# A change to a kernel

A Trainium2 kernel in Tile for eight cores. Each change is traced through the code before it is run; then its result is given, and at the end why.

## The inputs

From the reference program:

~~~python
kernel_name = 'mk_seq_preln_d1_jaxref_r4_332231'
_drawn_inputs = setup_float32
def setup_float32(seed: int=0):
    np.random.seed(seed)
    _w = jnp.asarray
    def _L0_attn_setup():
        import jax, jax.numpy as jnp
        import numpy as np
        B, S, QD = (2, 1024, 512)
        H, D = (32, 64)
        INNER = H * D
        key = jax.random.key(0)
        ks = jax.random.split(key, 6)
        scale = 1.0 / np.sqrt(QD)
        return {'hidden_states': jax.random.normal(ks[0], (B, S, QD), dtype=jnp.float32), 'Wq': jax.random.normal(ks[1], (QD, INNER), dtype=jnp.float32) * scale, 'Wk': jax.random.normal(ks[2], (QD, INNER), dtype=jnp.float32) * scale, 'Wv': jax.random.normal(ks[3], (QD, INNER), dtype=jnp.float32) * scale, 'Wo': jax.random.normal(ks[4], (INNER, QD), dtype=jnp.float32) * (1.0 / np.sqrt(INNER)), 'bo': jax.random.normal(ks[5], (QD,), dtype=jnp.float32) * 0.01}
    _L0_attn_in = _L0_attn_setup()
    def _L0_ffn_setup():
        import jax, jax.numpy as jnp
        import numpy as np
        E, TOP_K, D, H = (8, 2, 512, 352)
        B, S = (2, 512)
        key = jax.random.key(0)
        ks = jax.random.split(key, 8)
        x = jax.random.normal(ks[0], (B, S, D), dtype=jnp.float32)
        gate_w = jax.random.normal(ks[1], (E, D), dtype=jnp.float32) * (1.0 / np.sqrt(D))
        gate_b = jax.random.normal(ks[2], (E,), dtype=jnp.float32) * 0.01
        bias = jnp.zeros((E,), dtype=jnp.float32)
        w1 = jax.random.normal(ks[3], (E, H, D), dtype=jnp.float32) * (1.0 / np.sqrt(D))
        b1 = jax.random.normal(ks[4], (E, H), dtype=jnp.float32) * 0.01
        w2 = jax.random.normal(ks[5], (E, D, H), dtype=jnp.float32) * (1.0 / np.sqrt(H))
        b2 = jax.random.normal(ks[6], (E, D), dtype=jnp.float32) * 0.01
        return {'x': x, 'gate_w': gate_w, 'gate_b': gate_b, 'bias': bias, 'w1': w1, 'b1': b1, 'w2': w2, 'b2': b2}
    _L0_ffn_in = _L0_ffn_setup()
    _d = {'L0_attn_hidden_states': _L0_attn_in['hidden_states'], 'L0_attn_Wq': _L0_attn_in['Wq'], 'L0_attn_Wk': _L0_attn_in['Wk'], 'L0_attn_Wv': _L0_attn_in['Wv'], 'L0_attn_Wo': _L0_attn_in['Wo'], 'L0_attn_bo': _L0_attn_in['bo'], 'L0_ffn_gate_w': _L0_ffn_in['gate_w'], 'L0_ffn_gate_b': _L0_ffn_in['gate_b'], 'L0_ffn_bias': _L0_ffn_in['bias'], 'L0_ffn_w1': _L0_ffn_in['w1'], 'L0_ffn_b1': _L0_ffn_in['b1'], 'L0_ffn_w2': _L0_ffn_in['w2'], 'L0_ffn_b2': _L0_ffn_in['b2']}
    _x0 = _d['L0_attn_hidden_states']
    _d['L0_attn_hidden_states'] = jax.random.normal(jax.random.fold_in(jax.random.key(0), 1), (1, 2048, 512), dtype=_x0.dtype)
    del _x0
    return _d
def setup_float32(seed=0):
    import zlib
    import numpy as np
    out = dict(_drawn_inputs(seed))
    spreads = {'L0_ffn_bias': (0.0, 0.1)}
    factors = {'L0_ffn_b1': 8.0, 'L0_ffn_b2': 8.0}
    for name, (base, spread) in spreads.items():
        noise = np.random.default_rng([zlib.crc32(name.encode()), seed]).standard_normal(out[name].shape)
        drawn = base * np.exp(spread * noise) if base else spread * noise
        out[name] = jnp.asarray(drawn.astype(out[name].dtype))
    for name, factor in factors.items():
        out[name] = (out[name] * factor).astype(out[name].dtype)
    return out
def setup_inputs():
    return {k: jnp.asarray(v).astype(jnp.bfloat16) for k, v in setup_float32(0).items()}
~~~

## The kernel

This version passes the check below.

~~~python
from contextlib import ExitStack
from concourse import bass, mybir
from concourse.kernels.custom_comms.operand import get_peer_info
from concourse.libnrt import PhysicalAddress, logical_to_physical_core_id
F32 = mybir.dt.float32
BF16 = mybir.dt.bfloat16
U32 = mybir.dt.uint32
ALU = mybir.AluOpType
ACT = mybir.ActivationFunctionType
ENG = mybir.EngineType
CORES = ("core_a", "core_b", "hbm")
G = 2816
NT = 22
def first_of_chip(arm):
    rank = arm.logical % 8
    node = arm.node_id_4
    dst = PhysicalAddress.from_phys(logical_to_physical_core_id(arm.logical - rank, node), node)
    peer = get_peer_info(arm.pa, dst)
    mask, bits = 0, [b for b in range(16) if peer.peer_dma_mask >> b & 1][-8:]
    for b in bits:
        mask |= 1 << b
    assert len(bits) == 8
    return rank, dict(pid=peer.peer_pid, routing_id=peer.peer_routing_id, dma_engine_mask=mask)
def input_shard_spec():
    return {
        "L0_attn_hidden_states": (None, CORES, None),
        "L0_ffn_w1": (None, None, CORES),
        "L0_ffn_w2": (None, CORES, None),
    }
def kernel(tc, ins, outs):
    nc = tc.nc
    x_d = ins["L0_attn_hidden_states"]
    out_d = outs[0]
    def after(later, earlier, why):
        tc.add_manual_dep(later.ins, earlier.ins.name,
                          mybir.DependencyInfo(mybir.DependencyClass.Sync, mybir.DependencyReason.DATA), reason=why)
    def behind(later, earlier):
        tc.add_manual_dep(later.ins, earlier.ins.name,
                          mybir.DependencyInfo(mybir.DependencyClass.NoSync, mybir.DependencyReason.DATA),
                          reason="engine order")
    with ExitStack() as ctx:
        const = ctx.enter_context(tc.tile_pool(name="const", bufs=1))
        big = ctx.enter_context(tc.tile_pool(name="big", bufs=1))
        work = ctx.enter_context(tc.tile_pool(name="work", bufs=2))
        PS = bass.MemoryType.PSUM
        mm = ctx.enter_context(tc.tile_pool(name="mm", bufs=2, space=PS))
        nmp = ctx.enter_context(tc.tile_pool(name="nmp", bufs=2, space=PS))
        tpp = ctx.enter_context(tc.tile_pool(name="tpp", bufs=2, space=PS))
        dram = ctx.enter_context(tc.tile_pool(name="dram", bufs=1, space=bass.MemoryType.DRAM))
        ph1 = tc.alloc_tile_pool(name="ph1", bufs=1)
        kvr = [big.tile([128, 8, 65], BF16, name=f"kvr{g}") for g in range(2)]
        kvg = [big.tile([128, 8, 65], BF16, name=f"kvg{g}") for g in range(2)]
        w1a = big.tile([128, 4, G], BF16, name="w1a")
        w2a = big.tile([128, 8, NT, 64], BF16, name="w2a")
        OUT = ((0, 0, 512), (1, 0, 256), (1, 256, 256))
        og = [big.tile([128, 8, n], BF16, name=f"og{i}") for i, (_, _, n) in enumerate(OUT)]
        nc.scalar.preload_act_table_set("silu_and_others")
        warm = const.tile([128, 512], BF16, name="warm")
        warmed = nc.vector.memset(warm[:], 0.0)
        xs = [const.tile([128, 512], BF16, name=f"xs{t}") for t in range(2)]
        for t in range(2):
            nc.sync.dma_start(out=xs[t][:], in_=x_d[0, t * 128:(t + 1) * 128, :])
        w = {}
        def load_w2(e0, e1):
            for a in range(2):
                nc.sync.dma_start(out=w2s[64 * a:64 * a + 64, e0:e1, :],
                                  in_=ins["L0_ffn_w2"][4 * a + e0:4 * a + e1].rearrange("e d h -> d e h"))
        def load_w(nm, key, c, pool):
            tl = pool.tile([128, 4, 512], BF16, name=f"{nm}{c}")
            w[nm, c] = tl
            if c == 0 and pool is ph1:
                for k in (0, 2):
                    nc.sync.dma_start(
                        out=tl[:, k:k + 2, :],
                        in_=ins[key][k * 128:k * 128 + 256, 0:512].rearrange("(k p) n -> p k n", p=128))
                    if k == 0 and nm == "wk":
                        load_w2(0, 2)
                return None
            return nc.sync.dma_start(
                out=tl[:], in_=ins[key][:, c * 512:(c + 1) * 512].rearrange("(k p) n -> p k n", p=128))
        w1s = big.tile([128, 11, 2, 64], BF16, name="w1s")
        w2s = big.tile([128, 4, 352], BF16, name="w2s")
        load_w("wk", "L0_attn_Wk", 0, ph1)
        load_w("wv", "L0_attn_Wv", 0, ph1)
        last = None
        gw = const.tile([8, 512], BF16, name="gw")
        b1r = const.tile([128, 128], BF16, name="b1r")
        behind(nc.vector.memset(b1r[:], 0.0), warmed)
        bob = const.tile([128, 512], BF16, name="bob")
        gb2 = const.tile([128, 2, 8], BF16, name="gb2")
        for c in range(1, 4):
            load_w("wk", "L0_attn_Wk", c, ph1)
            if c == 1:
                load_w2(2, 4)
            if c == 2:
                for a in range(2):
                    nc.sync.dma_start(
                        out=w1s[:, :, a, :],
                        in_=ins["L0_ffn_w1"][4 * a:4 * a + 4].rearrange("e h d -> (e h) d").rearrange(
                            "(j p) d -> p j d", p=128))
            load_w("wv", "L0_attn_Wv", c, ph1)
            if c == 3:
                nc.sync.dma_start(out=gw[:], in_=ins["L0_ffn_gate_w"][:, :])
                nc.sync.dma_start(out=b1r[0:NT, :], in_=ins["L0_ffn_b1"][:, :].flatten().rearrange("(t p) -> t p", p=128))
                nc.sync.dma_start(out=bob[:], in_=ins["L0_attn_bo"][None, :].to_broadcast([128, 512]))
                nc.sync.dma_start(out=gb2[:, 0, :], in_=ins["L0_ffn_gate_b"][None, :].to_broadcast([128, 8]))
                nc.sync.dma_start(out=gb2[:, 1, :], in_=ins["L0_ffn_bias"][None, :].to_broadcast([128, 8]))
        for c in range(4):
            last = load_w("wq", "L0_attn_Wq", c, big)
        ident = const.tile([128, 128], BF16, name="ident")
        nc.gpsimd.memset(ident[:], 1.0)
        nc.gpsimd.affine_select(out=ident[:], in_=ident[:], pattern=[[1, 128]], base=0, channel_multiplier=-1,
                                compare_op=ALU.is_equal, fill=0.0)
        neghalf = const.tile([128, 1], F32, name="neghalf")
        nc.gpsimd.memset(neghalf[:], -0.5)
        half = const.tile([128, 1], F32, name="half")
        nc.gpsimd.memset(half[:], 0.5)
        def ln_stats(src):
            st = work.tile([128, 6], F32, name="st")
            mv = work.tile([128, 2], F32, name="mv")
            rs = work.tile([128, 2], F32, name="rs")
            nc.vector.bn_stats(out=st[:], in_=src)
            nc.vector.bn_aggr(out=mv[:], in_=st[:])
            nc.vector.tensor_scalar_add(rs[:, 1:2], mv[:, 1:2], 1e-5)
            nc.gpsimd.tensor_tensor(rs[:, 0:1], rs[:, 1:2], neghalf[:], ALU.pow)
            xc = work.tile([128, 4, 8, 16], F32, name="xc")
            nc.vector.tensor_scalar_sub(xc[:], src.rearrange("p (r k q) -> p k r q", r=8, k=4), mv[:, 0:1])
            return mv, rs, xc
        xnT = big.tile([128, 4, 256], BF16, name="xnT")
        xn = []
        rs1 = [const.tile([128, 1], F32, name=f"rs1{t}") for t in range(2)]
        clamp = [const.tile([128, 1], F32, name=f"clamp{t}") for t in range(2)]
        for t in range(2):
            junk = work.tile([128, 512], BF16, name="junk")
            mean = work.tile([128, 1], F32, name="mean")
            first = nc.vector.tensor_scalar(out=junk[:], in0=xs[t][:], scalar1=1.0 / 512, scalar2=None, op0=ALU.mult,
                                            op1=ALU.add, accum_out=mean[:])
            if t == 1:
                behind(first, centered)
            xn.append(work.tile([128, 512], BF16, name="xn"))
            centered = nc.vector.tensor_scalar_sub(xn[t][:], xs[t][:], mean[:, 0:1])
        vs, pows = [], []
        for t in range(2):
            st = work.tile([128, 6], F32, name="st")
            mv = work.tile([128, 2], F32, name="mv")
            behind(nc.vector.bn_stats(out=st[:], in_=xs[t][:]), centered)
            nc.vector.bn_aggr(out=mv[:], in_=st[:])
            vs.append(work.tile([128, 1], F32, name="v"))
            centered = nc.vector.tensor_scalar_add(vs[t][:], mv[:, 1:2], 1e-5)
            pows.append(nc.gpsimd.tensor_tensor(rs1[t][:], vs[t][:], neghalf[:], ALU.pow))
        for t in range(2):
            behind(nc.gpsimd.tensor_tensor(clamp[t][:], vs[t][:], half[:], ALU.pow), pows[1])
            nc.gpsimd.tensor_scalar_mul(clamp[t][:], clamp[t][:], 1e-6)
        K = [ph1.tile([128, 2048], BF16, name=f"K{t}") for t in range(2)]
        V = [ph1.tile([128, 16, 130], BF16, name=f"V{t}") for t in range(2)]
        for t in range(2):
            nc.gpsimd.memset(V[t][:].rearrange("p a (h e) -> p (a h) e", h=2)[:, :, 64:65], 1.0)
        sched = tc.manual_schedule(engines={ENG.PE})
        ctx.enter_context(sched)
        cc = ctx.enter_context(tc.collective(
            replica_groups=[list(range(8))],
            shared_outs=[kvr[0][:], kvr[1][:], kvg[0][:], kvg[1][:], w1a[:], w2a[:], *[o[:] for o in og]], sems=8))
        s_x0, s_x1, s_g1, s_w1, s_w2, *s_o = cc.sems
        ps = mm.tile([128, 512], F32, name="ps")
        for i in range(6):
            nc.tensor.matmul(ps[:], lhsT=warm[:, 0:128], rhs=warm[:], start=True, stop=True)
        def x_tr(t):
            tp = tpp.tile([128, 4, 128], BF16, name="tp")
            for k in range(4):
                nc.tensor.transpose(tp[:, k, :], xn[t][:, k * 128:(k + 1) * 128], ident[:])
            tok = slice(t * 128, t * 128 + 128)
            nc.scalar.copy(out=xnT[:, 0:2, tok], in_=tp[:, 0:2, :])
            return nc.scalar.copy(out=xnT[:, 2:4, tok], in_=tp[:, 2:4, :])
        pay = [big.tile([128, 8, 65], BF16, name=f"pay{g}") for g in range(2)]
        kvo = [big.tile([128, 65], BF16, name=f"kvo{g}") for g in range(2)]
        w2t = big.tile([128, NT, 64], BF16, name="w2t")
        w2sf = w2s[:].rearrange("p e h -> p (e h)")
        def proj_k(c):
            for t in range(2):
                if c < 2:
                    ps = nmp.tile([128, 512], F32, name="nm")
                else:
                    ps = mm.tile([128, 512], F32, name="ps")
                for k in range(4):
                    nc.tensor.matmul(ps[:], lhsT=xnT[:, k, t * 128:(t + 1) * 128], rhs=w["wk", c][:, k, :],
                                     start=k == 0, stop=k == 3)
                e = nc.scalar.activation(out=K[t][:, c * 512:(c + 1) * 512], in_=ps[:], func=ACT.Relu,
                                     scale=rs1[t][:, 0:1])
            return e
        def proj_v(c, gather=None):
            for t in range(2):
                ps = mm.tile([128, 512], F32, name="ps")
                for k in range(4):
                    nc.tensor.matmul(ps[:], lhsT=xnT[:, k, t * 128:(t + 1) * 128], rhs=w["wv", c][:, k, :],
                                     start=k == 0, stop=k == 3)
                e = nc.vector.tensor_scalar_mul(
                    V[t][:].rearrange("p a (h e) -> p (a h) e", h=2)[:, 8 * c:8 * c + 8, 0:64],
                    ps[:].rearrange("p (a e) -> p a e", a=8), rs1[t][:, 0:1])
                if gather is not None and t == 0:
                    n, _, red = gather(0)
                    behind(red, e)
                elif gather is not None:
                    behind(e, red)
            return gather and n
        def kvpairs(g):
            ps = nmp.tile([128, 2, 512], F32, name="nm")
            for c in range(2):
                for i in range(4):
                    p = 8 * g + 4 * c + i
                    for t in range(2):
                        for h in range(2):
                            nc.tensor.matmul(ps[64 * h:64 * h + 64, c, 65 * i:65 * i + 65],
                                             lhsT=K[t][:, p * 128 + 64 * h:p * 128 + 64 * h + 64],
                                             rhs=V[t][:, p, 65 * h:65 * h + 65], start=t == 0, stop=t == 1,
                                             tile_position=(0, 64 * h))
            nc.vector.tensor_copy(out=pay[g][:].rearrange("p (c a) e -> p c (a e)", c=2), in_=ps[:, :, 0:260])
        def kv_share(g):
            n = cc.remote_dma_broadcast_einops(kvr[g][:], pay[g][:], remote_sem=(s_x0, s_x1)[g],
                                               rearrange="R P S F -> S P R F")
            trig = cc.last_trigger
            if g:
                cc.wait_inc(s_x1, n_g0 + n, acquire=[kvg[0][:], kvr[1][:]])
            else:
                cc.wait_inc(s_x0, n, acquire=[kvr[0][:]])
            return trig
        def kv_gather(g):
            with nc.allow_low_precision("summed in fp32, then rounded to the matmul's bf16"):
                red = nc.vector.reduce_sum(out=kvo[g][:], in_=kvr[g][:].rearrange("p r c -> p c r"),
                                           axis=mybir.AxisListType.X)
            n = cc.remote_dma_broadcast_einops(kvg[g][:], kvo[g][:], remote_sem=(s_x1, s_g1)[g],
                                               repeat="R p c -> S p R c")
            last = cc.last_trigger
            if g:
                cc.wait_inc(s_g1, n, acquire=[kvg[1][:]])
            return n, last, red
        w1t = big.tile([128, 11, 128], BF16, name="w1t")
        HALVES = ((0, 6), (6, 11))
        W2_HALVES = ((0, 5), (5, 11))
        def w2_tr(b):
            lo, hi = W2_HALVES[b]
            if b:
                tp = tpp.tile([128, 6, 128], BF16, name="tp")
            else:
                tp = mm.tile([128, 6, 128], BF16, name="ps")
            for j in range(lo, hi):
                nc.tensor.transpose(tp[:, j - lo, :], w2sf[:, j * 128:(j + 1) * 128], ident[:])
            return tp
        def w2_copy(b, tp):
            lo, hi = W2_HALVES[b]
            return nc.scalar.copy(out=w2t[:].rearrange("p (a j) d -> p j a d", a=2)[:, lo:hi, :, :],
                           in_=tp[:, 0:hi - lo, :].rearrange("p j (a d) -> p j a d", a=2))
        def w1_tr(b):
            lo, hi = HALVES[b]
            tp = tpp.tile([128, 6, 128], BF16, name="tp")
            for j in range(lo, hi):
                nc.tensor.transpose(tp[:, j - lo, :], w1s[:, j, :, :].rearrange("p a d -> p (a d)"), ident[:])
            nc.vector.tensor_copy(out=w1t[:, lo:hi, :], in_=tp[:, 0:hi - lo, :])
        x_tr(0)
        last_x = x_tr(1)
        behind(w2_copy(0, w2_tr(0)), last_x)
        proj_k(0)
        proj_v(0)
        proj_k(1)
        proj_v(1)
        proj_k(2)
        kvpairs(0)
        share0 = kv_share(0)
        proj_v(2)
        proj_k(3)
        n_g0 = proj_v(3, kv_gather)
        n1 = 0
        def send_w1(kk, dep=None):
            a, k = divmod(kk, 4)
            n = cc.remote_dma_broadcast_einops(
                w1a[:, k, a * 1408:a * 1408 + 1408],
                w1t[16 * kk:16 * kk + 16, :, :].rearrange("p j c -> p (j c)"), remote_sem=s_w1,
                repeat="R p c -> S (R p) c")
            if dep is not None:
                after(cc.last_trigger, dep, "behind the loads")
            return n
        iota8 = const.tile([128, 8], F32, name="iota8")
        nc.gpsimd.iota(iota8[:], pattern=[[1, 8]], base=0, channel_multiplier=0, allow_small_or_imprecise_dtypes=True)
        xb = [const.tile([128, 512], F32, name=f"xb{t}") for t in range(2)]
        for t in range(2):
            behind(nc.gpsimd.tensor_add(xb[t][:], xs[t][:], bob[:]), share0)
        gb = const.tile([128, 8], F32, name="gb")
        nc.gpsimd.tensor_add(gb[:], gb2[:, 0, :], gb2[:, 1, :])
        gwp = const.tile([128, 4, 8, 16], BF16, name="gwp")
        nc.gpsimd.memset(gwp[:], 0.0)
        behind(nc.gpsimd.tensor_copy(out=gwp[0:8], in_=gw[:].rearrange("e (r k q) -> e k r q", r=8, k=4)), share0)
        cT = [const.tile([128, 128], BF16, name=f"cT{t}") for t in range(2)]
        cbl = [const.tile([128, 128], BF16, name=f"cbl{t}") for t in range(2)]
        for t in range(2):
            nc.gpsimd.memset(cbl[t][:], 0.0)
        gwT = const.tile([128, 4, 8], BF16, name="gwT")
        b1T = const.tile([128, NT], F32, name="b1T")
        def small_tr():
            tp = tpp.tile([128, 4 * 8 + NT], F32, name="tp")
            for k in range(4):
                nc.tensor.matmul(tp[:, 8 * k:8 * k + 8], lhsT=gwp[:, k, :, :].rearrange("e r q -> e (r q)"),
                                 rhs=ident[:, 0:8], start=True, stop=True)
            nc.tensor.matmul(tp[:, 32:32 + NT], lhsT=b1r[:], rhs=ident[:, 0:NT], start=True, stop=True)
            nc.vector.tensor_copy(out=gwT[:].rearrange("p a b -> p (a b)"), in_=tp[:, 0:32])
            nc.vector.tensor_copy(out=b1T[:], in_=tp[:, 32:32 + NT])
        qT = big.tile([128, 16, 256], BF16, name="qT")
        def qproj(j, between=lambda: None):
            ps = mm.tile([128, 2, 256], F32, name="ps")
            for i in range(2):
                if i:
                    between()
                p = 2 * j + i
                for k in range(4):
                    nc.tensor.matmul(ps[:, i, :], lhsT=w["wq", p // 4][:, k, (p % 4) * 128:(p % 4 + 1) * 128],
                                     rhs=xnT[:, k, :], start=k == 0, stop=k == 3)
            nc.scalar.activation(out=qT[:, 2 * j:2 * j + 2, :], in_=ps[:], func=ACT.Relu)
        qproj(0)
        kvpairs(1)
        ph1.release()
        ph2 = ctx.enter_context(tc.tile_pool(name="ph2", bufs=1, reuse_waits="tile"))
        wo = []
        for c in range(4):
            wo.append(big.tile([128, 4, 512], BF16, name=f"wo{c}"))
        def load_wo(c, dep=None):
            d = nc.sync.dma_start(
                out=wo[c][:],
                in_=ins["L0_attn_Wo"][c * 512:(c + 1) * 512, :].rearrange("(k p) n -> p k n", p=128))
            if dep is not None:
                after(d, dep, "behind the exchange")
            return d
        load_wo(0, kv_share(1))
        w1_tr(0)
        qproj(1)
        w1_tr(1)
        qproj(2)
        small_tr()
        n1 = send_w1(0)
        _, x2t, red = kv_gather(1)
        for c in range(1, 4):
            d = load_wo(c, x2t)
        for kk in range(1, 3):
            n1 += send_w1(kk)
        for kk in range(3, 8):
            n1 += send_w1(kk, d)
        cc.wait_inc(s_w1, n1, acquire=[w1a[:]])
        qproj(3)
        aT = [ph2.tile([128, 16, 128], BF16, name=f"aT{t}") for t in range(2)]
        aN = [ph2.tile([128, 16, 2, 64], BF16, name=f"aN{t}") for t in range(2)]
        def attn(*slots, first=None):
            ps = nmp.tile([128, 2, 512], F32, name="nm")
            i = 0
            for t, p0, n in slots:
                for p in range(p0, p0 + n):
                    for h in range(2):
                        nc.tensor.matmul(ps[:, h, 65 * i:65 * i + 65],
                                         lhsT=qT[64 * h:64 * h + 64, p, t * 128:(t + 1) * 128],
                                         rhs=kvg[p // 8][64 * h:64 * h + 64, p % 8, :], start=True, stop=True,
                                         tile_position=(64 * h, 0))
                    i += 1
            rc = work.tile([128, 2, 7], F32, name="rc")
            pv = ps[:, :, 0:65 * i].rearrange("p h (a e) -> p h a e", e=65)
            a = 0
            for t, p0, n in slots:
                e = nc.vector.tensor_scalar_max(rc[:, :, a:a + n], pv[:, :, a:a + n, 64], clamp[t][:, 0:1])
                a += n
            if first is not None:
                behind(e, first)
            nc.vector.reciprocal(rc[:, :, 0:i], rc[:, :, 0:i])
            a = 0
            for t, p0, n in slots:
                nc.vector.tensor_mul(aN[t][:, p0:p0 + n, :, :].rearrange("p a h e -> p h a e"),
                                     pv[:, :, a:a + n, 0:64],
                                     rc[:, :, a:a + n].unsqueeze(3).to_broadcast([128, 2, n, 64]))
                a += n
        def attn_tr(t, b):
            tp = tpp.tile([128, 8, 128], BF16, name="tp")
            for i in range(8):
                nc.tensor.transpose(tp[:, i, :], aN[t][:, b * 8 + i, :, :].rearrange("p h e -> p (h e)"), ident[:])
            for i, j in ((0, 2), (2, 4), (4, 8)):
                nc.scalar.copy(out=aT[t][:, b * 8 + i:b * 8 + j, :], in_=tp[:, i:j, :])
        x2 = [ph2.tile([128, 512], F32, name=f"x2{t}") for t in range(2)]
        xT = ph2.tile([128, 4, 2, 128], BF16, name="xT")
        xTl = ph2.tile([128, 4, 2, 128], BF16, name="xTl")
        cb = [ph2.tile([128, 8, 128], BF16, name=f"cb{t}") for t in range(2)]
        hs = ph2.tile([128, NT, 2, 128], BF16, name="hs")
        hw = ph2.tile([128, NT, 2, 128], BF16, name="hw")
        acc = {}
        def wo_mm(t, lo, hi):
            if lo == 0:
                acc[t] = mm.tile([128, 512], F32, name="ps")
            for p in range(lo, hi):
                nc.tensor.matmul(acc[t][:], lhsT=aT[t][:, p, :], rhs=wo[p // 4][:, p % 4, :],
                                 start=p == 0, stop=p == 15)
        hilo = {}
        gate = {}
        b2g = [[ph2.tile([128, 512], BF16, name=f"b2g{t}{j}") for j in range(2)] for t in range(2)]
        def ln2(t):
            nc.vector.tensor_add(x2[t][:], acc[t][:], xb[t][:])
            mv, rs, xc = ln_stats(x2[t][:])
            hi = work.tile([128, 4, 8, 16], BF16, name="hi")
            lo = work.tile([128, 4, 8, 16], BF16, name="lo")
            nc.vector.tensor_scalar_mul(hi[:], xc[:], rs[:, 0:1])
            nc.vector.scalar_tensor_tensor(out=lo[:], in0=xc[:], scalar=rs[:, 0:1], in1=hi[:], op0=ALU.mult,
                                           op1=ALU.subtract)
            hilo[t] = hi, lo
        def ln2_tr(t, which):
            src, dst = hilo[t][which], (xT, xTl)[which]
            tp = tpp.tile([128, 4, 128], BF16, name="tp")
            for k in range(4):
                nc.tensor.transpose(tp[:, k, :], src[:, k, :, :].rearrange("p r q -> p (r q)"), ident[:])
            if t == 0 and which == 0:
                nc.scalar.copy(out=dst[:, :, t, :], in_=tp[:])
            else:
                nc.vector.tensor_copy(out=dst[:, :, t, :], in_=tp[:])
        def score(t):
            sps = tpp.tile([128, 8], F32, name="tp")
            n = 0
            for src in (xT, xTl):
                for k in range(4):
                    nc.tensor.matmul(sps[:], lhsT=src[:, k, t, :], rhs=gwT[:, k, :], start=n == 0, stop=n == 7)
                    n += 1
            sc = work.tile([128, 8], F32, name="sc")
            nc.vector.tensor_add(sc[:], sps[:], gb[:])
            m8 = work.tile([128, 8], F32, name="m8")
            ix = work.tile([128, 8], U32, name="ix")
            ixf = work.tile([128, 2], F32, name="ixf")
            nc.vector.max(out=m8[:], in_=sc[:])
            df = work.tile([128, 1], F32, name="df")
            nc.vector.tensor_sub(df[:], m8[:, 0:1], m8[:, 1:2])
            nc.vector.max_index(out=ix[:], in_max=m8[:], in_values=sc[:])
            for j in range(2):
                nc.gpsimd.indirect_dma_start(b2g[t][j][:], None, ins["L0_ffn_b2"][:, :],
                                             bass.IndirectOffsetOnAxis(ap=ix[:, j:j + 1], axis=0))
            nc.vector.tensor_copy(out=ixf[:], in_=ix[:, 0:2])
            th = work.tile([128, 1], F32, name="th")
            nc.scalar.activation(out=th[:], in_=df[:], func=ACT.Tanh, scale=0.5)
            pp = work.tile([128, 2], F32, name="pp")
            nc.vector.tensor_scalar(out=pp[:, 0:1], in0=th[:], scalar1=0.5, scalar2=0.5, op0=ALU.mult, op1=ALU.add)
            nc.vector.tensor_scalar(out=pp[:, 1:2], in0=th[:], scalar1=-0.5, scalar2=0.5, op0=ALU.mult, op1=ALU.add)
            c1 = work.tile([128, 8], F32, name="c1")
            c2 = work.tile([128, 8], F32, name="c2")
            nc.vector.tensor_scalar(out=c1[:], in0=iota8[:], scalar1=ixf[:, 0:1], scalar2=pp[:, 0:1],
                                    op0=ALU.is_equal, op1=ALU.mult)
            nc.vector.tensor_scalar(out=c2[:], in0=iota8[:], scalar1=ixf[:, 1:2], scalar2=pp[:, 1:2],
                                    op0=ALU.is_equal, op1=ALU.mult)
            gate[t] = pp, nc.vector.tensor_add(cbl[t][:, 0:8], c1[:], c2[:])
        def add_b2(t, earlier):
            for j in range(2):
                behind(nc.vector.scalar_tensor_tensor(out=x2[t][:], in0=b2g[t][j][:], scalar=gate[t][0][:, j:j + 1],
                                                      in1=x2[t][:], op0=ALU.mult, op1=ALU.add), earlier)
        def comb_t(t):
            tp = tpp.tile([128, 128], BF16, name="tp")
            nc.tensor.transpose(tp[:], cbl[t][:], ident[:])
            nc.vector.tensor_copy(out=cT[t][:], in_=tp[:])
            cd = dram.tile([8, 128], BF16, name=f"cd{t}")
            nc.sync.dma_start(out=cd[:], in_=cT[t][0:8, :])
            nc.sync.dma_start(out=cb[t][:].rearrange("p e c -> p (e c)"),
                              in_=cd[:].rearrange("e c -> (e c)")[None, :].to_broadcast([128, 1024]))
        def s1(t, b):
            lo, hi = 4 * b, min(NT, 4 * b + 4)
            if b % 3 == 2:
                ps = nmp.tile([128, 4, 128], F32, name="nm")
            else:
                ps = mm.tile([128, 4, 128], F32, name="ps")
            for tt in range(lo, hi):
                for k in range(4):
                    nc.tensor.matmul(ps[:, tt - lo, :], lhsT=w1a[:, k, tt * 128:(tt + 1) * 128], rhs=xT[:, k, t, :],
                                     start=k == 0, stop=k == 3)
            for tt in range(lo, hi):
                nc.scalar.activation(out=hs[:, tt, t, :], in_=ps[:, tt - lo, :], func=ACT.Silu,
                                     bias=b1T[:, tt:tt + 1])
        def weigh(t):
            for tt in range(NT):
                e0, e1 = (tt * 128) // 352, (tt * 128 + 127) // 352
                last = nc.vector.tensor_mul(hw[:, tt, t, :], hs[:, tt, t, :], cb[t][:, e1, :])
                if e0 != e1:
                    a = e1 * 352 - tt * 128
                    last = nc.vector.tensor_mul(hw[0:a, tt, t, :], hs[0:a, tt, t, :], cb[t][0:a, e0, :])
            return last
        def s2(t, r0, r1):
            n = r1 - r0
            ps = nmp.tile([128, 2, 512], F32, name="nm")
            o = ps[:, 0, 0:64 * n]
            for tt in range(NT):
                nc.tensor.matmul(o.rearrange("p (r d) -> p r d", r=n), lhsT=hw[:, tt, t, :],
                                 rhs=w2a[:, r0:r1, tt, :], start=tt == 0, stop=tt == NT - 1)
            i = t + (t and r0 // 4)
            out = og[i][:, 0, 64 * r0 - OUT[i][1]:64 * r1 - OUT[i][1]]
            nc.vector.tensor_add(out, o, x2[t][:, 64 * r0:64 * r1])
        def emit(*pieces):
            for arm in tc.SwitchCoreId([ENG.Pool, ENG.SP], n=256):
                rank, route = first_of_chip(arm)
                for i, c0, c1 in pieces:
                    t, o0, n = OUT[i]
                    if rank:
                        cc.remote_dma(og[i][:, rank, c0:c1], og[i][:, 0, c0:c1], remote_sem=s_o[i], **route)
                    elif c1 == n:
                        cc.wait_inc(s_o[i], 56 * sum(p[0] == i for p in pieces), acquire=[og[i][:]])
                        nc.sync.dma_start(
                            out=out_d[0, :, o0:o0 + n].rearrange("(r t p) d -> t p r d", r=8, t=2)[t], in_=og[i][:])
        attn((0, 0, 6), first=red)
        attn((1, 0, 6))
        qproj(4)
        qproj(5)
        qproj(6, lambda: (attn((0, 6, 4)), attn((1, 6, 4))))
        qproj(7)
        attn_tr(0, 0)
        w2_copy(1, w2_tr(1))
        attn((0, 10, 6))
        attn((1, 10, 6))
        wo_mm(0, 0, 4)
        attn_tr(1, 0)
        n2 = cc.remote_dma_broadcast_einops(
            w2a[:].rearrange("p r a b -> p r (a b)"), w2t[:].rearrange("p a b -> p (a b)"), remote_sem=s_w2,
            repeat="R p c -> S p R c")
        cc.wait_inc(s_w2, n2, acquire=[w2a[:]])
        wo_mm(0, 4, 7)
        attn_tr(0, 1)
        attn_tr(1, 1)
        wo_mm(0, 7, 16)
        ln2(0)
        wo_mm(1, 0, 13)
        ln2_tr(0, 0)
        wo_mm(1, 13, 15)
        ln2_tr(0, 1)
        wo_mm(1, 15, 16)
        s1(0, 0)
        score(0)
        ln2(1)
        s1(0, 1)
        s1(0, 2)
        s1(0, 3)
        ln2_tr(1, 0)
        s1(0, 4)
        ln2_tr(1, 1)
        comb_t(0)
        s1(0, 5)
        score(1)
        s1(1, 0)
        s1(1, 1)
        s1(1, 2)
        comb_t(1)
        add_b2(0, gate[1][1])
        weigh(0)
        s1(1, 3)
        s1(1, 4)
        s1(1, 5)
        s2(0, 0, 4)
        s2(0, 4, 8)
        add_b2(1, weigh(1))
        s2(1, 0, 4)
        s2(1, 4, 7)
        s2(1, 7, 8)
        emit((0, 0, 256), (0, 256, 512), (1, 0, 256), (2, 0, 192), (2, 192, 256))
~~~

## The check

Each version is built for the chip and then run in the instruction-level simulator with its race detector on. The run must end, and the outputs must be finite and agree with the reference within bounds. A version can fail by a data race, a semaphore race, a deadlock, NaN or inf, wrong values, a read of memory that it has not written, or a refusal by the build. The simulator fills memory that was never written with NaN and refuses most reads of bytes that still belong to an earlier tile. Tile gives a tile its slot at its first write; tiles of one tag take their slots in the order in which the code first writes them, while other ready work may be reordered; a deadlock over slots is found when the kernel is built. The race detector takes semaphore waits and drains, with what follows from them, as order. Queue order serves between TensorE's matmuls and transposes, except in the row-tile case below; on another engine it does not order a compute instruction's write after an earlier compute instruction's read, whatever the distance. It also counts as data races, when nothing orders them, two engines on one PSUM bank and 32-partition quadrant, reads included; two matmuls from different row tiles of one tiling mode into one bank and quadrant; and two Pool instructions in which different Q7 cores both read or both write the same 16 partitions, the cores being counted from each operand's start partition. A wait on an engine's compute instruction covers its earlier compute instructions. Most reads of SBUF or PSUM bytes last written under another tensor's name are refused, padding included.

## Change 1, to the kernel above

~~~diff
--- before.py
+++ after.py
@@ -49,7 +49,8 @@
         dram = ctx.enter_context(tc.tile_pool(name="dram", bufs=1, space=bass.MemoryType.DRAM))
         ph1 = tc.alloc_tile_pool(name="ph1", bufs=1)
         kvr = [big.tile([128, 8, 65], BF16, name=f"kvr{g}") for g in range(2)]
-        kvg = [big.tile([128, 8, 65], BF16, name=f"kvg{g}") for g in range(2)]
+        zg = [big.tile([128, 8, 2], BF16, name=f"zg{g}") for g in range(2)]
+        mg = [big.tile([128, 8, 512], BF16, name=f"mg{g}") for g in range(2)]
         w1a = big.tile([128, 4, G], BF16, name="w1a")
         w2a = big.tile([128, 8, NT, 64], BF16, name="w2a")
         OUT = ((0, 0, 512), (1, 0, 256), (1, 256, 256))
@@ -82,7 +83,6 @@
         w2s = big.tile([128, 4, 352], BF16, name="w2s")
         load_w("wk", "L0_attn_Wk", 0, ph1)
         load_w("wv", "L0_attn_Wv", 0, ph1)
-        last = None
         gw = const.tile([8, 512], BF16, name="gw")
         b1r = const.tile([128, 128], BF16, name="b1r")
         behind(nc.vector.memset(b1r[:], 0.0), warmed)
@@ -105,8 +105,12 @@
                 nc.sync.dma_start(out=bob[:], in_=ins["L0_attn_bo"][None, :].to_broadcast([128, 512]))
                 nc.sync.dma_start(out=gb2[:, 0, :], in_=ins["L0_ffn_gate_b"][None, :].to_broadcast([128, 8]))
                 nc.sync.dma_start(out=gb2[:, 1, :], in_=ins["L0_ffn_bias"][None, :].to_broadcast([128, 8]))
+        wom = big.tile([128, 2, 512], BF16, name="wom")
+        pid = nc.sync.partition_id()
+        for g in range(2):
+            nc.sync.dma_start(out=wom[:, g, :], in_=ins["L0_attn_Wo"][bass.ds(pid * 128 + 1024 * g, 128), :])
         for c in range(4):
-            last = load_w("wq", "L0_attn_Wq", c, big)
+            load_w("wq", "L0_attn_Wq", c, big)
         ident = const.tile([128, 128], BF16, name="ident")
         nc.gpsimd.memset(ident[:], 1.0)
         nc.gpsimd.affine_select(out=ident[:], in_=ident[:], pattern=[[1, 128]], base=0, channel_multiplier=-1,
@@ -115,6 +119,20 @@
         nc.gpsimd.memset(neghalf[:], -0.5)
         half = const.tile([128, 1], F32, name="half")
         nc.gpsimd.memset(half[:], 0.5)
+        hmask = const.tile([128, 2], BF16, name="hmask")
+        nc.gpsimd.memset(hmask[:], 0.0)
+        nc.gpsimd.memset(hmask[0:64, 0:1], 1.0)
+        nc.gpsimd.memset(hmask[64:128, 1:2], 1.0)
+        sel = const.tile([128, 8, 128], BF16, name="sel")
+        nc.gpsimd.memset(sel[:], 1.0)
+        s64 = sel[:].rearrange("r p c -> r (p c)")
+        nc.gpsimd.affine_select(out=s64, in_=s64, pattern=[[1, 1024]], base=0, channel_multiplier=-64,
+                                compare_op=ALU.is_ge, fill=0.0)
+        nc.gpsimd.affine_select(out=s64, in_=s64, pattern=[[-1, 1024]], base=63, channel_multiplier=64,
+                                compare_op=ALU.is_ge, fill=0.0)
+        rb = [const.tile([128, 2, 128], BF16, name=f"rb{g}") for g in range(2)]
+        for g in range(2):
+            nc.gpsimd.memset(rb[g][:], 0.0)
         def ln_stats(src):
             st = work.tile([128, 6], F32, name="st")
             mv = work.tile([128, 2], F32, name="mv")
@@ -159,8 +177,8 @@
         ctx.enter_context(sched)
         cc = ctx.enter_context(tc.collective(
             replica_groups=[list(range(8))],
-            shared_outs=[kvr[0][:], kvr[1][:], kvg[0][:], kvg[1][:], w1a[:], w2a[:], *[o[:] for o in og]], sems=8))
-        s_x0, s_x1, s_g1, s_w1, s_w2, *s_o = cc.sems
+            shared_outs=[kvr[0][:], kvr[1][:], zg[0][:], zg[1][:], mg[0][:], mg[1][:], w1a[:], w2a[:], *[o[:] for o in og]], sems=9))
+        s_x0, s_x1, s_g1, s_m1, s_w1, s_w2, *s_o = cc.sems
         ps = mm.tile([128, 512], F32, name="ps")
         for i in range(6):
             nc.tensor.matmul(ps[:], lhsT=warm[:, 0:128], rhs=warm[:], start=True, stop=True)
@@ -219,20 +237,40 @@
                                                rearrange="R P S F -> S P R F")
             trig = cc.last_trigger
             if g:
-                cc.wait_inc(s_x1, n_g0 + n, acquire=[kvg[0][:], kvr[1][:]])
+                cc.wait_inc(s_x1, n_g0 + n, acquire=[zg[0][:], kvr[1][:]])
             else:
                 cc.wait_inc(s_x0, n, acquire=[kvr[0][:]])
             return trig
+        zb = [big.tile([128, 2], BF16, name=f"zb{g}") for g in range(2)]
+        kvd = [big.tile([128, 2, 64], BF16, name=f"kvd{g}") for g in range(2)]
+        kvt = [big.tile([128, 128], BF16, name=f"kvt{g}") for g in range(2)]
+        mo = [big.tile([128, 512], BF16, name=f"mo{g}") for g in range(2)]
         def kv_gather(g):
             with nc.allow_low_precision("summed in fp32, then rounded to the matmul's bf16"):
                 red = nc.vector.reduce_sum(out=kvo[g][:], in_=kvr[g][:].rearrange("p r c -> p c r"),
                                            axis=mybir.AxisListType.X)
-            n = cc.remote_dma_broadcast_einops(kvg[g][:], kvo[g][:], remote_sem=(s_x1, s_g1)[g],
+            z = nc.vector.tensor_mul(zb[g][:], kvo[g][:, 64:65].to_broadcast([128, 2]), hmask[:])
+            n = cc.remote_dma_broadcast_einops(zg[g][:], zb[g][:], remote_sem=(s_x1, s_g1)[g],
                                                repeat="R p c -> S p R c")
             last = cc.last_trigger
+            d = nc.vector.tensor_mul(kvd[g][:], kvo[g][:, 0:64].unsqueeze(1).to_broadcast([128, 2, 64]),
+                                     hmask[:].unsqueeze(2).to_broadcast([128, 2, 64]))
             if g:
-                cc.wait_inc(s_g1, n, acquire=[kvg[1][:]])
-            return n, last, red
+                cc.wait_inc(s_g1, n_m0 + n, acquire=[mg[0][:], zg[1][:]])
+            return n, last, d
+        def kv_tr(g):
+            tp = tpp.tile([128, 128], BF16, name="tp")
+            nc.tensor.transpose(tp[:], kvd[g][:].rearrange("p h e -> p (h e)"), ident[:])
+            nc.vector.tensor_copy(out=kvt[g][:], in_=tp[:])
+        def kv_wo(g):
+            ps = mm.tile([128, 512], F32, name="ps")
+            nc.tensor.matmul(ps[:], lhsT=kvt[g][:], rhs=wom[:, g, :], start=True, stop=True)
+            nc.scalar.copy(out=mo[g][:], in_=ps[:])
+            n = cc.remote_dma_broadcast_einops(mg[g][:], mo[g][:], remote_sem=(s_g1, s_m1)[g],
+                                               repeat="R p c -> S p R c")
+            if g:
+                cc.wait_inc(s_m1, n, acquire=[mg[1][:]])
+            return n
         w1t = big.tile([128, 11, 128], BF16, name="w1t")
         HALVES = ((0, 6), (6, 11))
         W2_HALVES = ((0, 5), (5, 11))
@@ -317,66 +355,45 @@
         kvpairs(1)
         ph1.release()
         ph2 = ctx.enter_context(tc.tile_pool(name="ph2", bufs=1, reuse_waits="tile"))
-        wo = []
-        for c in range(4):
-            wo.append(big.tile([128, 4, 512], BF16, name=f"wo{c}"))
-        def load_wo(c, dep=None):
-            d = nc.sync.dma_start(
-                out=wo[c][:],
-                in_=ins["L0_attn_Wo"][c * 512:(c + 1) * 512, :].rearrange("(k p) n -> p k n", p=128))
-            if dep is not None:
-                after(d, dep, "behind the exchange")
-            return d
-        load_wo(0, kv_share(1))
+        kv_share(1)
         w1_tr(0)
+        kv_tr(0)
         qproj(1)
+        n_m0 = kv_wo(0)
         w1_tr(1)
         qproj(2)
         small_tr()
-        n1 = send_w1(0)
-        _, x2t, red = kv_gather(1)
-        for c in range(1, 4):
-            d = load_wo(c, x2t)
-        for kk in range(1, 3):
+        kv_gather(1)
+        n1 = 0
+        for kk in range(3):
             n1 += send_w1(kk)
-        for kk in range(3, 8):
-            n1 += send_w1(kk, d)
-        cc.wait_inc(s_w1, n1, acquire=[w1a[:]])
         qproj(3)
-        aT = [ph2.tile([128, 16, 128], BF16, name=f"aT{t}") for t in range(2)]
-        aN = [ph2.tile([128, 16, 2, 64], BF16, name=f"aN{t}") for t in range(2)]
-        def attn(*slots, first=None):
-            ps = nmp.tile([128, 2, 512], F32, name="nm")
-            i = 0
-            for t, p0, n in slots:
-                for p in range(p0, p0 + n):
-                    for h in range(2):
-                        nc.tensor.matmul(ps[:, h, 65 * i:65 * i + 65],
-                                         lhsT=qT[64 * h:64 * h + 64, p, t * 128:(t + 1) * 128],
-                                         rhs=kvg[p // 8][64 * h:64 * h + 64, p % 8, :], start=True, stop=True,
-                                         tile_position=(64 * h, 0))
-                    i += 1
-            rc = work.tile([128, 2, 7], F32, name="rc")
-            pv = ps[:, :, 0:65 * i].rearrange("p h (a e) -> p h a e", e=65)
-            a = 0
-            for t, p0, n in slots:
-                e = nc.vector.tensor_scalar_max(rc[:, :, a:a + n], pv[:, :, a:a + n, 64], clamp[t][:, 0:1])
-                a += n
-            if first is not None:
-                behind(e, first)
-            nc.vector.reciprocal(rc[:, :, 0:i], rc[:, :, 0:i])
-            a = 0
-            for t, p0, n in slots:
-                nc.vector.tensor_mul(aN[t][:, p0:p0 + n, :, :].rearrange("p a h e -> p h a e"),
-                                     pv[:, :, a:a + n, 0:64],
-                                     rc[:, :, a:a + n].unsqueeze(3).to_broadcast([128, 2, n, 64]))
-                a += n
-        def attn_tr(t, b):
-            tp = tpp.tile([128, 8, 128], BF16, name="tp")
-            for i in range(8):
-                nc.tensor.transpose(tp[:, i, :], aN[t][:, b * 8 + i, :, :].rearrange("p h e -> p (h e)"), ident[:])
-            for i, j in ((0, 2), (2, 4), (4, 8)):
-                nc.scalar.copy(out=aT[t][:, b * 8 + i:b * 8 + j, :], in_=tp[:, i:j, :])
+        qn = ph2.tile([128, 16, 2, 128], BF16, name="qn")
+        rT = [ph2.tile([128, 2, 128], BF16, name=f"rT{g}") for g in range(2)]
+        def den(g):
+            ps = tpp.tile([128, 2, 8, 2], F32, name="tp")
+            for t in range(2):
+                for p in range(8):
+                    nc.tensor.matmul(ps[:, t, p, :], lhsT=qT[:, 8 * g + p, t * 128:(t + 1) * 128],
+                                     rhs=zg[g][:, p, :], start=True, stop=True)
+            r32 = work.tile([128, 2, 8, 2], F32, name="r32")
+            for t in range(2):
+                nc.vector.tensor_scalar_max(r32[:, t], ps[:, t], clamp[t][:, 0:1])
+            with nc.allow_low_precision("a factor of a bf16 matmul operand"):
+                nc.vector.reciprocal(rb[g][:, :, 0:16], r32[:].rearrange("p t a h -> p t (a h)"))
+        def den_tr(g):
+            tp = tpp.tile([128, 2, 128], BF16, name="tp")
+            for t in range(2):
+                nc.tensor.transpose(tp[:, t, :], rb[g][:, t, :], ident[:])
+            nc.vector.tensor_copy(out=rT[g][:], in_=tp[:])
+        def spread(p0):
+            ps = nmp.tile([128, 4, 2, 128], F32, name="nm")
+            for p in range(p0, p0 + 4):
+                nc.tensor.matmul(ps[:, p - p0, :, :], lhsT=sel[:, p % 8, :], rhs=rT[p // 8][:], start=True, stop=True)
+            for i in (0, 2):
+                nc.vector.tensor_mul(qn[:, p0 + i:p0 + i + 2, :, :],
+                                     qT[:, p0 + i:p0 + i + 2, :].rearrange("p a (t c) -> p a t c", t=2),
+                                     ps[:, i:i + 2, :, :])
         x2 = [ph2.tile([128, 512], F32, name=f"x2{t}") for t in range(2)]
         xT = ph2.tile([128, 4, 2, 128], BF16, name="xT")
         xTl = ph2.tile([128, 4, 2, 128], BF16, name="xTl")
@@ -388,7 +405,7 @@
             if lo == 0:
                 acc[t] = mm.tile([128, 512], F32, name="ps")
             for p in range(lo, hi):
-                nc.tensor.matmul(acc[t][:], lhsT=aT[t][:, p, :], rhs=wo[p // 4][:, p % 4, :],
+                nc.tensor.matmul(acc[t][:], lhsT=qn[:, p, t, :], rhs=mg[p // 8][:, p % 8, :],
                                  start=p == 0, stop=p == 15)
         hilo = {}
         gate = {}
@@ -497,28 +514,33 @@
                         cc.wait_inc(s_o[i], 56 * sum(p[0] == i for p in pieces), acquire=[og[i][:]])
                         nc.sync.dma_start(
                             out=out_d[0, :, o0:o0 + n].rearrange("(r t p) d -> t p r d", r=8, t=2)[t], in_=og[i][:])
-        attn((0, 0, 6), first=red)
-        attn((1, 0, 6))
-        qproj(4)
-        qproj(5)
-        qproj(6, lambda: (attn((0, 6, 4)), attn((1, 6, 4))))
+        kv_tr(1)
+        qproj(4, lambda: den(0))
+        kv_wo(1)
+        for kk in range(3, 8):
+            n1 += send_w1(kk)
+        cc.wait_inc(s_w1, n1, acquire=[w1a[:]])
+        qproj(5, lambda: den_tr(0))
+        spread(0)
+        qproj(6)
+        spread(4)
         qproj(7)
-        attn_tr(0, 0)
         w2_copy(1, w2_tr(1))
-        attn((0, 10, 6))
-        attn((1, 10, 6))
-        wo_mm(0, 0, 4)
-        attn_tr(1, 0)
         n2 = cc.remote_dma_broadcast_einops(
             w2a[:].rearrange("p r a b -> p r (a b)"), w2t[:].rearrange("p a b -> p (a b)"), remote_sem=s_w2,
             repeat="R p c -> S p R c")
         cc.wait_inc(s_w2, n2, acquire=[w2a[:]])
-        wo_mm(0, 4, 7)
-        attn_tr(0, 1)
-        attn_tr(1, 1)
-        wo_mm(0, 7, 16)
+        wo_mm(0, 0, 4)
+        den(1)
+        wo_mm(0, 4, 8)
+        den_tr(1)
+        wo_mm(1, 0, 1)
+        spread(8)
+        spread(12)
+        wo_mm(1, 1, 4)
+        wo_mm(0, 8, 16)
         ln2(0)
-        wo_mm(1, 0, 13)
+        wo_mm(1, 4, 13)
         ln2_tr(0, 0)
         wo_mm(1, 13, 15)
         ln2_tr(0, 1)
~~~

### Trace

1. Hunks in order.
- `kvg` goes; `zg` [128,8,2] and `mg` [128,8,512] enter pool `big`.
- The unused `last` goes. `wom` [128,2,512] is loaded from `L0_attn_Wo` at a `partition_id` offset.
- New Pool constants: `hmask` (three memsets, the third at partition 64), `sel` (memset, two selects), `rb` (two memsets).
- `shared_outs` gains two entries; nine semaphores with `s_m1`.
- `kv_gather` sends `zg` and writes `kvd`; `kv_tr` and `kv_wo` are new (tags `tp`, `ps`).
- `wo`, `aT`, `aN`, `attn` go; `qn`, `rT`, `den`, `den_tr`, `spread` come (tags `tp`, `nm`).
- `wo_mm` reads `qn` and `mg`; the closing order is rewritten.

2. Do the semaphore names add up? `s_x0, s_x1, s_g1, s_m1, s_w1, s_w2, *s_o` takes six and leaves three for `s_o`, indices 0 to 2, as `OUT` has three entries. Nine matches `sems=9`.

3. Can one wait be met by other increments? `s_x1` receives `zg[0]` and the second `kvr` exchange, and is waited once for `n_g0 + n`. `s_g1` receives `mg[0]` from `kv_wo(0)` and `zg[1]` from `kv_gather(1)`, with the single wait `n_m0 + n`. That sum needs both sends from every peer. `n_m0 = kv_wo(0)` is assigned before `kv_gather(1)` runs. `s_m1` has one sender and one wait. The totals are final totals.

4. Does a cycle arise across cores? `mg[0]` needs `kvo[0]`, hence `kvr[0]`, hence each peer's `pay[0]`. `zg[1]` needs `kvr[1]`. `kv_wo(1)` needs `kvd[1]`, whose inputs do not include the `s_g1` wait. In `proj_v(3, kv_gather)`, `d` follows the t=0 eviction and the t=1 eviction follows `d`; `d` needs the first exchange only, triggered earlier at `kv_share(0)`. No cycle shows. The removed `after` edges only delayed loads and w1 sends, and the `wo` loads they served are gone.

5. Is the mathematics kept? On rank r, `kvo[g]` is pair 8g+r, rows (h, d), with the normaliser in column 64. `wom[:, g, :]` holds rows `pid*128+1024*g`, the pair's 128 features. `kvd` is block diagonal in h; its transpose against `wom` gives rows (h, d) by 512. For `den`, `zg` column h is nonzero only in its own 64 rows, so output [t,p,h] is that head's denominator. `rb` column 2p+h transposes to row 2p+h. `sel` keeps x−64r ≥ 0 and 63−x+64r ≥ 0, that is r = x//64 with x = 128p+c, so row 2p+h. `spread` therefore gives the right reciprocal, and `wo_mm` sums over all pairs. Rounding is bf16 at a few more points, comparable with the old `aN`.

6. Is every new byte written before use? `rb` is zeroed over all 128 columns, then columns 0–15 are written, so the transpose reads defined data. `sel` is defined on all partitions. `den(0)` in `qproj(4)` reads `qT` pairs 0–7, done by `qproj(0)` to `qproj(3)`. `spread(0)` and `spread(4)` use pairs 0–7; `spread(8)` and `spread(12)` come after `den_tr(1)` and `qproj(7)`. `wo_mm(0,0,8)` uses `qn` 0–7 and `mg[0]`; `wo_mm(1,0,1)` uses `qn` 0; pairs 8–15 follow the last spread and the `s_m1` acquire.

7. PSUM. Pools take 2, 4 and 2 banks. `spread` has 4·256·4 = 4096 bytes, two banks, each matmul 1024 bytes inside one bank. Each `tensor_mul` reads one bank and has one PSUM input. `den` uses 128 bytes. `acc[0]` and `acc[1]` hold both `ps` slots from `wo_mm(1, 0, 1)`; nothing between there and `ln2(0)` asks for `ps`, and `s1(0, 1)` comes after `ln2(1)`. No slot cycle. No new matmul is a partial row tile.

8. Space: `mg` takes 16384 bytes where `wo` took 16384; `qn` and `rT` take 9216 where `aT` and `aN` took 16384. The other additions are a few KiB. No pressure.

9. Is the Pool sequence around `hmask` ordered? The lines are `nc.gpsimd.memset(hmask[:], 0.0)`, `nc.gpsimd.memset(hmask[0:64, 0:1], 1.0)`, `nc.gpsimd.memset(hmask[64:128, 1:2], 1.0)`, then `nc.gpsimd.memset(sel[:], 1.0)`. Counting cores from the operand's start, the full memset gives partitions 64–79 to core 4, and 112–127 to core 7. The third memset starts at 64, so core 0 writes 64–79 and core 3 writes 112–127. Different cores thus write the same 16-partition groups. The Trainium skill (GPSIMD Engine Reference) states that consecutive Pool instructions are no barrier between Q7 cores and that a wait on the producer's semaphore is needed where one reads partitions that a different core wrote in the preceding one.

10. Is there such a wait? Between `hmask[:]` and `hmask[64:128, 1:2]` column 1 overlaps, so a dependency exists and a wait may come from it. Between `hmask[64:128, 1:2]` and `sel[:]` no byte is shared, so no data dependency is recorded. Neither line carries a `behind` or `after`, and `behind` would be NoSync in any case. The `sel` memset has core 4 write partitions 64–79 while core 0 may still be writing there. The first affine_select waits for the `sel` memset, which is too late for the pair itself. Should the scheduler put another Pool instruction next, such as a `rb` or `V` memset, it also covers partitions 64–127 from start 0. Every other operand of a Pool compute instruction starts at partition 0, so this is the only access with a shifted core map. By the check's rule this pair counts as a data race.

11. Operand legality elsewhere: `reciprocal` to bf16 stands under `allow_low_precision`; broadcasts are on inputs; `tensor_mul` for `zb` and `kvd` reads SBUF on VectorE. The `wom` load uses a runtime offset on SP with 128 rows, top row 7·128+1024+127 = 2047, inside the 2048 rows.

12. Weighing: exchange counts, mathematics, slots and first writes close. The one open place is `nc.gpsimd.memset(hmask[64:128, 1:2], 1.0)` beside full-height Pool writes with no wait between. It would be flagged on every schedule unless the builder adds a wait for core maps, which the printed lines do not show. The forecast is a data race.

Verdict before the run: it fails with a data race (chance of passing: 36 in 100).

### Result

The version passed the check.

## Why change 1 passed

A near version read memory that it had not written, or went out of bounds:

~~~text
concourse.bass_interp.WorkerFailure: Worker process crashed during simulation: 1 (exit code 1), 4 (exit code 1), 5 (exit code 1), 7 (exit code 1), 8 (exit code 1)
Worker 1 raised RuntimeError: Attempt to read data for sbuf tensor qT_444 (id: 92) accessed memory that's uninitialized
(The other workers' errors are in this exception's `raised`, and on stderr.)
~~~

From that version to this one:

~~~diff
--- before.py
+++ after.py
@@ -368,4 +368,5 @@
         for kk in range(3):
             n1 += send_w1(kk)
+        qproj(3)
         qn = ph2.tile([128, 16, 2, 128], BF16, name="qn")
         rT = [ph2.tile([128, 2, 128], BF16, name=f"rT{g}") for g in range(2)]
@@ -515,6 +516,5 @@
                             out=out_d[0, :, o0:o0 + n].rearrange("(r t p) d -> t p r d", r=8, t=2)[t], in_=og[i][:])
         kv_tr(1)
-        qproj(4)
-        den(0)
+        qproj(4, lambda: den(0))
         kv_wo(1)
         for kk in range(3, 8):
~~~

The place to check is the read of `qT` in `den(0)`. Its loop reads `qT[:, 8 * g + p, ...]`, pairs 0 to 7 for g=0. Each `qproj(j)` writes `qT[:, 2 * j:2 * j + 2, :]`, so pairs 6 and 7 come only from `qproj(3)`, which stands before `kv_tr(1)`. With it, `qproj(0)` to `qproj(3)` cover all eight pairs. Running `den(0)` inside `qproj(4)` is harmless, since that call writes pairs 8 and 9.

The near version lacks `qproj(3)`, and its message names an uninitialised read of `qT_444`. The message does not name the reader; likely it is `den(0)`, the first in the code to read pairs 6 and 7, and `spread(4)` reads them later. Tile orders a read after a write that exists and cannot supply a missing one. The deciding rule, that most reads of never-written SBUF are refused, comes from the check and the message; the pair arithmetic comes from the code.

The sums also hold: `cc.wait_inc` makes later accesses of its `acquire` buffers wait, and `n_g0 + n` and `n_m0 + n` each cover both broadcasts on their slot.

The trace in hindsight. Steps 10 and 12 went wrong. The core map in step 9 is right, and the hazard is real on trn2. Step 10's "By the check's rule this pair counts as a data race" assumed that no printed dependency between `hmask[64:128, 1:2]` and `sel[:]` meant no wait in the built program. What keeps that pair unreported is not shown by any printed line; a builder wait is possible. The pass does not settle the chip.

What the code did show is the overlapping pair: `hmask[:]` and `hmask[64:128, 1:2]` share column 1, so Tile tracks a write after a write and orders them. Step 12 should have left the other pair as possible, not "on every schedule unless".

Step 6 closed the place that broke in the near version, with the right pairs. Step 7 omits `s1(0, 0)`, which takes a `ps` slot before `ln2(1)`; `ln2(0)` has freed the slot of `acc[0]`, so its conclusion stands.

To carry over. When a change drops or reorders calls that each fill part of a tile, list the index ranges written before each new reader and check that they cover its whole range, here pairs 0 to 7 of `qT` for `den(0)`.
